# A change to a kernel

A Trainium2 kernel in raw Bass. Each change is traced through the code before it is run; then its result is given, and at the end why.

## The inputs

From the reference program:

~~~python
kernel_name = 'mk_gnn_preln_d4_gnn_r32_c42d46'
~~~

The reference program's inputs, by name, type and shape:

~~~text
x: float32 [3125, 64]
src: int32 [103125]
dst: int32 [103125]
edge_attr_16: float32 [103125, 16]
L0_gnn_W1l: float32 [64, 64]
L0_gnn_b1: float32 [64]
L0_gnn_W1r: float32 [64, 64]
L0_gnn_W2l: float32 [64, 64]
L0_gnn_b2: float32 [64]
L0_gnn_W2r: float32 [64, 64]
L0_gnn_W3l: float32 [64, 64]
L0_gnn_b3: float32 [64]
L0_gnn_W3r: float32 [64, 64]
L1_gnn_W_e: float32 [64, 16]
L1_gnn_b_e: float32 [64]
L1_gnn_eps: float32 [1]
L1_gnn_W1: float32 [128, 64]
L1_gnn_b1: float32 [128]
L1_gnn_gamma: float32 [128]
L1_gnn_beta: float32 [128]
L1_gnn_W2: float32 [64, 128]
L1_gnn_b2: float32 [64]
L2_gnn_W_l: float32 [64, 64]
L2_gnn_b_l: float32 [64]
L2_gnn_W_r: float32 [64, 64]
L2_gnn_b_r: float32 [64]
L2_gnn_W_e: float32 [16, 64]
L2_gnn_att: float32 [4, 16]
L2_gnn_bias: float32 [64]
L2_gnn_gamma: float32 [64]
L2_gnn_beta: float32 [64]
L3_gnn_attn_w: float32 [128]
~~~

## The kernel

This version passes the check below. Parts that the changes do not touch are left out, as marked.

~~~python
from contextlib import ExitStack
import concourse.bass as bass
from concourse import mybir
F32 = mybir.dt.float32
I32 = mybir.dt.int32
ALU = mybir.AluOpType
ACT = mybir.ActivationFunctionType
AX_X = mybir.AxisListType.X
PE_ENGINE = mybir.EngineType.PE
SP_ENGINE = mybir.EngineType.SP
P = 128
N, E, D, DE, HEADS = 3125, 103125, 64, 16, 4
D2 = 2 * D
NB = -(-N // P)
NPAD = NB * P
TAIL = N - (NB - 1) * P
NT = -(-E // P)
G, RING = 4, 4
BODY = G * RING
NQ = -(-(NT + NB - 1) // BODY) * BODY
ITERS = NQ // BODY
QB = -(-NQ // P) + (1 if NQ % P == 0 else 0)
QPAD = QB * P
HALO = P + 2
W = D + HEADS
PER_BANK = 512 // W
PASSES = 6
BIG = 1.0e38
EPS = 1e-5
GROUPS = [(4 * g, min(4, NB - 4 * g)) for g in range(-(-NB // 4))]
BANKS = [(k, PER_BANK * k, min(PER_BANK, NB - PER_BANK * k)) for k in range(-(-NB // PER_BANK))]
def build(nc, x, src_flat, dst_flat, attr_t, w_sage, b_sage, we1, w1t, b1, gamma1, beta1, eps1, w2t, b2,
          wlr, we2, att, bias2, gamma2, beta2, attn, out):
    with ExitStack() as ctx:
        def sb(name, shape, dt=F32):
            return ctx.enter_context(nc.sbuf_tensor(name, shape, dt))
        def sem(name):
            return ctx.enter_context(nc.semaphore(name))
        def dram(name, shape, dt=F32):
            return nc.dram_tensor(name, shape, dt, kind="Internal")
# ... lines 41 to 47 left out
        X = sb("X", [P, NB, D])
        C = sb("C", [P, NB, D2])
        CZ = sb("CZ", [P, 2 * NPAD])
        CT = CZ[:, 0:NPAD]
        ZT = CZ[:, NPAD:2 * NPAD]
        wk = CZ[:, 0:6 * QB * P].rearrange("p (k j e) -> p k j e", k=6, e=P)
        HT = sb("HT", [P, NPAD])
        XR = sb("XR", [P, NB + 1, D])
        AD = sb("AD", [P, NB + 1])
# ... lines 57 to 62 left out
        GB = sb("GB", [P, BODY, W])
        OH = sb("OH", [P, BODY, P])
        OT = sb("OT", [P, RING, G * P])
        MS = sb("MS", [P, BODY, W])
        MR = sb("MR", [P, BODY, W])
        AT = sb("AT", [DE + 1, BODY * P])
        LG = sb("LG", [P, QPAD, HEADS])
        tq = sb("tq", [P, HEADS, P * 2])
        flags = sb("flags", [P, 4, NQ])
        V = sb("V", [P, NQ])
        FW = sb("FW", [P, NQ])
        BW = sb("BW", [P, NQ])
# ... lines 75 to 84 left out
        CD = OH[:, :, :].rearrange("p a b -> p (a b)")[:, 0:2 * NT].rearrange("p (k t) -> p k t", k=2)
# ... lines 86 to 99 left out
        we2s = sb("we2s", [DE, D])
        att_s = sb("att_s", [P, D])
        attn_s = sb("attn_s", [P, D2])
        ps = ctx.enter_context(nc.psum_tensor("ps", [P, 8, 512], F32))
# ... lines 104 to 108 left out
        S = {n: sem(n) for n in names}
        class Own:
            def __init__(self, eng, s):
                self.eng, self.s, self.n = eng, s, 0
            def __call__(self, ins):
                self.n += 1
                ins.then_inc(self.s, 1)
                self.eng.wait_ge(self.s, self.n)
        own_dve, own_act = sem("own_dve"), sem("own_act")
        sqrt_no = [0]
        SHARED = ("staged", "gathered", "attr", "xg_stored", "xg_loaded", "table_ready", "table_stored", "sums_zeroed",
                  "sums_done", "slot_free", "onehot_ready", "tr", "tr_read", "mm", "mm_read", "bk", "bk_read")
        STAGES = {"tr": ["n0", "n1", "n2", "n3a", "n4a", "n4b"], "mm": ["n0", "n1", "n2", "n3a", "n3b", "n4a"],
                  "bk": ["n0", "n1", "n2", "n3b", "n4b"]}
        def gone(kind, s_):
            return len(GROUPS) * STAGES[kind].index(s_)
        class Named(dict):
            def __missing__(self, key):
                if key[0] in SHARED:
                    name = "_".join(map(str, key[:1] + key[2:]))
                    if name not in ring_sems:
                        ring_sems[name] = sem(name)
                    self[key] = ring_sems[name]
                else:
                    self[key] = sem("_".join(map(str, key)))
                return self[key]
        ring_sems = {}
        K, T = Named(), Named()
# ... lines 137 to 139 left out
        sp_went_on = sem("sp_went_on")
# ... lines 141 to 144 left out
        def acc_view(k, nb):
            return ps[:, k, 0:nb * W].rearrange("p (b w) -> p b w", w=W)
        def loads(engine, row, q0):
            top = [3 * 512 + (PER_BANK - 1) * W, NB * D, (NT - 1) * P, NB][row]
            return nc.values_load_multi_w_load_instructions(
                rows[0:1, row, bass.ds(q0, G)], engines=[engine], min_val=0, max_val=top,
                skip_runtime_bounds_check_because="clamped on the chip when the rows are made")[1]
        @block.sync
        def _(sp):
            sp.dma_start(halo_d[:, :], bass.AP(dst_flat.tensor, 0, [[P, NT], [1, HALO]])).then_inc(S["halo_made"], 16)
            for k, at in enumerate((1, P)):
                sp.dma_start(edge_i[0:1, k, :], bass.AP(dst_flat.tensor, at, [[P * NT, 1], [P, NT]])).then_inc(S["edges_loaded"], 16)
            sp.wait_ge(S["consts_set"], 1)
            sp.dma_start(X[:, 0:NB - 1, :], x[0:(NB - 1) * P, :].rearrange("(b p) d -> p b d", p=P)).then_inc(S["x_loaded"], 16)
# ... lines 159 to 168 left out
            sp.wait_ge(S["rows_stored"], 16)
            sp.dma_start(rows[0:1, :, :], bass.AP(pair_rows_d, 0, [[4 * QPAD, 1], [QPAD, 4], [1, QPAD]])).then_inc(S["rows_loaded"], 16)
            sp.wait_ge(S["flags_ready"], 1)
            for f in range(4):
                sp.dma_start(flags_d[f, :].rearrange("(j p e) -> p j e", p=P, e=P), wk[:, f, :, :]).then_inc(S["flags_stored"], 16)
            sp.wait_ge(S["flags_stored"], 64)
            for f in range(4):
                sp.dma_start(flags[:, f, :], flags_d[f, 0:P * NQ].rearrange("(r s) -> r s", r=P)).then_inc(S["flags_loaded"], 16)
            def store_table(p, cols):
                sp.wait_ge(K["table_ready", p], p + 1)
                sp.dma_start(tables[p][:, 0:D].rearrange("(b c) d -> c b d", c=P), cols[:, :, :]).then_inc(K["table_stored", p], 16)
            def stage(p, n, r):
                q0 = sp.snap(n * G)
                free, stored = sp.snap(n + 1 + p * (RING + ITERS * RING)), sp.snap(n + 1)
                sp.wait_ge(K["slot_free", p], free)
                if p >= 4:
                    sp.sem_inc(sp_went_on, 1)
                    sp.wait_ge(K["store_free", p], stored)
                sp.dma_start(idx[:, G * r:G * r + G], src_i[:, bass.ds(q0, G)]).then_inc(K["staged", p, r], 16)
            def load_attr(p, n, r):
                cols = loads(SP_ENGINE, 2, n * G)
                free = sp.snap(n + 1)
                sp.wait_ge(K["attr_free3"] if p == 3 else K["attr_free", p], free)
                sp.sem_inc(sp_went_on, 1)
                for j, col in enumerate(cols):
                    at = (G * r + j) * P
                    sp.dma_start(AT[0:DE, at:at + P], attr_t[:, bass.ds(col, P)]).then_inc(K["attr", p, r], 16)
            def gather_pass(p):
                with sp.Fori(0, ITERS) as i:
                    for r in range(RING):
                        stage(p, i * RING + r, r)
                        if p in (3, 4):
                            load_attr(p, i * RING + r, r)
            for p in range(3):
                store_table(p, C[:, :, D:D2])
                if p == 0:
                    sp.wait_ge(S["rows_loaded"], 16)
                    sp.wait_ge(S["pt_copied"], 2 * QB)
                gather_pass(p)
            store_table(3, C[:, :, D:D2])
            gather_pass(3)
            store_table(4, C[:, :, 0:D])
# ... lines 211 to 230 left out
            def weighted_sums(p, k):
                sp.wait_ge(K["store_free", p], RING + ITERS * RING)
                with sp.Fori(0, ITERS) as i:
                    for r in range(RING):
                        q0 = sp.snap((i * RING + r) * G)
                        sp.wait_ge(K["b_free", p], i * RING + r + 1)
                        sp.dma_start(GB[:, G * r:G * r + G, 0:D], gathered_d[k][:, bass.ds(q0, G), :]).then_inc(K["xg_loaded", p, r], 16)
            gather_pass(4)
            relayout_and_weigh(4, HEADS, 0)
# ... lines 240 to 250 left out
        def _(pool):
# ... lines 252 to 259 left out
            for p in range(PASSES):
                pool.wait_ge(K["table_stored", p], 16 * p + 16)
                with pool.Fori(0, ITERS) as i:
                    for r in range(RING):
                        pool.wait_ge(K["staged", p, r], 16 * i + 16 + 16 * ITERS * p)
                        pool.sem_inc(batches_begun, 1)
                        for j in range(G):
                            s = G * r + j
                            pool.indirect_dma_start(GB[:, s, 0:D], None, tables[p][:, 0:D],
                                                    bass.IndirectOffsetOnAxis(ap=idx[:, s:s + 1], axis=0)).then_inc(K["gathered", p, r], 16)
        @block.tensor
        def _(pe):
            def transposes(s_, C_in, src_of, wait_in):
                for g, (b0, nb) in enumerate(GROUPS):
                    pe.wait_ge(T["in_ready", s_], wait_in(g))
                    if g >= 2:
                        pe.wait_ge(T["tr_read", s_], g - 1 + gone("tr", s_))
                    for j in range(nb):
                        ins = nc.tensor.transpose(ps[0:C_in, 4 + g % 2, j * P:(j + 1) * P], src_of(b0 + j), ident[:, :])
                    ins.then_inc(T["tr", s_], 1)
            def products(s_, rows_out, lhsT, rhs, ready, ready_from=0):
                for g, (b0, nb) in enumerate(GROUPS):
                    pe.wait_ge(ready, g + 1 + ready_from)
                    if g >= 2:
                        pe.wait_ge(T["mm_read", s_], g - 1 + gone("mm", s_))
                    nc.tensor.matmul(ps[0:rows_out, 6 + g % 2, 0:nb * P], lhsT, rhs(b0 * P, (b0 + nb) * P),
                                     start=True, stop=True).then_inc(T["mm", s_], 1)
            def back(s_, C_in, src_of, ready, ready_from=0):
                for g, (b0, nb) in enumerate(GROUPS):
                    pe.wait_ge(ready, g + 1 + ready_from)
                    if g >= 2:
                        pe.wait_ge(T["bk_read", s_], g - 1 + gone("bk", s_))
                    for j in range(nb):
                        ins = nc.tensor.transpose(ps[:, g % 2, j * D:j * D + C_in], src_of((b0 + j) * P, (b0 + j + 1) * P),
                                                  ident[0:C_in, 0:C_in])
                    ins.then_inc(T["bk", s_], 1)
            def add_up(p, n, r, moving, width, free):
                for j, col in enumerate(loads(PE_ENGINE, 0, n * G)):
                    ins = nc.tensor.matmul(psf[:, bass.ds(col, width)], OH[:, G * r + j, :], moving[:, G * r + j, 0:width],
                                           start=False, stop=False, skip_group_check=True)
                ins.then_inc(free, 1)
            pe.wait_ge(S["ident_made"], 1)
            pe.wait_ge(S["edge_rows"], 1)
            for k in range(2):
                for c in range(2):
                    a, b = c * 512, min(NT, c * 512 + 512)
                    ins = nc.tensor.matmul(ps[:, 2 * k + c, 0:b - a], ones[0:1, :], edge_f[0:1, 2 + k, a:b], start=True, stop=True)
            ins.then_inc(S["edge_bc"], 1)
            pe.wait_ge(S["flags_ready"], 1)
            pe.wait_ge(S["cd_copied"], 1)
            for k in range(2):
                for j in range(QB):
                    n = k * QB + j
                    if n >= 4:
                        pe.wait_ge(S["pt_copied"], n - 3)
                    nc.tensor.transpose(ps[:, 4 + n % 4, 0:P], wk[:, 4 + k, j, :], ident[:, :]).then_inc(S["pt"], 1)
            pe.wait_ge(S["rows_loaded"], 16)
            pe.wait_ge(S["pt_copied"], 2 * QB)
            for p in range(3):
                pe.wait_ge(K["sums_zeroed", p], p + 1)
                with pe.Fori(0, ITERS) as i:
                    for r in range(RING):
                        pe.wait_ge(K["gathered", p, r], 16 * G * i + 16 * G + 16 * G * ITERS * p)
                        pe.wait_ge(K["onehot_ready", p], i * RING + r + 1 + p * ITERS * RING)
                        add_up(p, i * RING + r, r, GB, D + (p == 0), K["slot_free", p])
                nc.tensor.transpose(ps[:, 5, 0:P], ident[:, :], ident[:, :]).then_inc(K["sums_done", p], 1)
                s_ = f"n{p}"
                transposes(s_, P, lambda b: C[:, b, :], lambda g: 1)
# ... lines 328 to 332 left out
            def edge_terms3(n, r, i1):
                pe.wait_ge(K["attr", 3, r], 16 * G * i1)
                pe.wait_ge(K["ef_free3"], n + 1)
                for j in range(G):
                    ins = nc.tensor.matmul(ps[:, 4 + r, j * D:(j + 1) * D], AT[:, (G * r + j) * P:(G * r + j + 1) * P],
                                           we1s[:, :], start=True, stop=True)
                ins.then_inc(K["ef_ready3"], 1)
            pe.wait_ge(K["sums_zeroed", p], p + 1)
            with pe.Fori(0, ITERS) as i:
                for r in range(RING):
                    n = i * RING + r
                    edge_terms3(n, r, i + 1)
                    pe.wait_ge(K["onehot_ready", p], n + 1 + p * ITERS * RING)
                    pe.wait_ge(K["msg_ready3"], n + 1)
                    add_up(p, n, r, MR, D, K["onehot_free", p])
            nc.tensor.transpose(ps[:, 5, 0:P], ident[:, :], ident[:, :]).then_inc(K["sums_done", p], 1)
            transposes("n3a", D, lambda b: C[:, b, 0:D], lambda g: 1)
            products("n3a", P, w1s[:, :], lambda a, b: CT[0:D, a:b], T["tr_read", "n3a"], gone("tr", "n3a"))
            pe.wait_ge(bn_out, 1)
            products("n3b", D, w2s[:, :], lambda a, b: ZT[:, a:b], T["in_ready", "n3b"])
            back("n3b", D, lambda a, b: HT[0:D, a:b], T["mm_read", "n3b"], gone("mm", "n3b"))
            transposes("n4a", D, lambda b: C[:, b, D:D2], lambda g: 1)
            for g, (b0, nb) in enumerate(GROUPS):
                pe.wait_ge(T["tr_read", "n4a"], g + 1 + gone("tr", "n4a"))
                if g >= 2:
                    pe.wait_ge(T["mm_read", "n4a"], g - 1 + gone("mm", "n4a"))
                for j in range(nb):
                    ins = nc.tensor.matmul(ps[:, 6 + g % 2, j * P:(j + 1) * P], HT[0:D + 1, (b0 + j) * P:(b0 + j + 1) * P],
                                           wlrs[:, :], start=True, stop=True)
                ins.then_inc(T["mm", "n4a"], 1)
            def logits_pass(p):
                def turn(n, r):
                    pe.wait_ge(K["onehot_ready", p], n + 1 + p * ITERS * RING)
                    pe.wait_ge(K["tr_free", p], n + 1)
                    for j in range(G):
                        ins = nc.tensor.transpose(ps[:, r, j * P:(j + 1) * P], OH[:, G * r + j, :], ident[:, :])
                    ins.then_inc(K["tr_ready", p], 1)
                with pe.Fori(0, ITERS) as i:
                    for r in range(RING):
                        n = i * RING + r
                        turn(n, r)
                        pe.wait_ge(K["ot_ready", p], n + 1)
                        pe.wait_ge(K["g_free", p], n + 1)
                        if p == 4:
                            pe.wait_ge(K["attr", 4, r], 16 * G * i + 16 * G + 16 * G * ITERS)
                        for j, col in enumerate(loads(PE_ENGINE, 1 if p == 4 else 3, n * G)):
                            ot = OT[:, r, j * P:(j + 1) * P]
                            if p == 4:
                                nc.tensor.matmul(ps[:, 4 + r, j * D:(j + 1) * D], ot,
                                                 XR[:, :, :].rearrange("p b d -> p (b d)")[:, bass.ds(col, D)], start=True, stop=False)
                                ins = nc.tensor.matmul(ps[:, 4 + r, j * D:(j + 1) * D], AT[0:DE, (G * r + j) * P:(G * r + j + 1) * P],
                                                       we2s[:, :], start=False, stop=True)
                            else:
                                ins = nc.tensor.matmul(ps[:, 4 + r, j:j + 1], ot, AD[:, bass.ds(col, 1)], start=True, stop=True)
                        ins.then_inc(K["g_ready", p], 1)
            def relayout(p, H):
                pe.wait_ge(K["logits_done", p], 1)
                for j in range(QB):
                    if j >= 2:
                        pe.wait_ge(K["lt_copied", p], j - 1)
                    for h in range(H):
                        ins = nc.tensor.transpose(ps[:, j % 2, h * P:(h + 1) * P], LG[:, j * P:(j + 1) * P, h], ident[:, :])
                    ins.then_inc(K["lt", p], 1)
                for h in range(H):
                    for d in range(2):
                        n = 2 * h + d
                        pe.wait_ge(K["carry_t", p], n + 1)
                        nc.tensor.transpose(ps[0:1, 2, 0:P], car[:, 0:1], ident[:, :])
                        nc.tensor.transpose(ps[0:1, 2, P:2 * P], car[:, 1:2], ident[:, :]).then_inc(K["carry_row", p], 1)
                        pe.wait_ge(K["carry_t", p], n + 1)
                        pe.wait_ge(K["carry_back", p], 2 * n + 1)
                        nc.tensor.transpose(ps[:, 3, 0:1], crow[0:1, 1, :], ident[0:1, 0:1]).then_inc(K["carry_row", p], 1)
                        pe.wait_ge(K["carry_back", p], 2 * n + 2)
                for j in range(QB):
                    m = min(P, NQ - j * P)
                    pe.wait_ge(K["wt_loaded", p, j % 2], 16 * (j // 2) + 16)
                    if j >= 2:
                        pe.wait_ge(K["wt_copied", p], j - 1)
                    for h in range(H):
                        ins = nc.tensor.transpose(ps[:, j % 2, h * P:h * P + m], tq[0:m, h, (j % 2) * P:(j % 2 + 1) * P], ident[0:m, 0:m])
                    ins.then_inc(K["wt", p], 1)
            def weighted_sums(p, H):
                pe.wait_ge(K["sums_zeroed", p], p + 1)
                with pe.Fori(0, ITERS) as i:
                    for r in range(RING):
                        n = i * RING + r
                        pe.wait_ge(K["b_onehot_ready", p], n + 1)
                        pe.wait_ge(K["b_msg_ready", p], n + 1)
                        add_up(p, n, r, MS, D + H, K["b_free", p])
                nc.tensor.transpose(ps[:, 5, 0:P], ident[:, :], ident[:, :]).then_inc(K["sums_done", p], 1)
            logits_pass(4)
            relayout(4, HEADS)
# ... lines 425 to 431 left out
        def _(act):
            own = Own(act, own_act)
            def root():
                sqrt_no[0] += 1
            def sqrt_step(k, out_, in_):
                act.wait_ge(S["sqrt_in"], k)
                nc.scalar.activation(out_, in_, ACT.Sqrt).then_inc(S["sqrt_out"], 1)
            def read_tr(s_, rows_, dst):
                for g, (b0, nb) in enumerate(GROUPS):
                    act.wait_ge(T["tr", s_], g + 1 + gone("tr", s_))
                    nc.scalar.copy(dst[0:rows_, b0 * P:(b0 + nb) * P], ps[0:rows_, 4 + g % 2, 0:nb * P]).then_inc(T["tr_read", s_], 1)
            def read_mm(s_, rows_, dst, func, bias):
                for g, (b0, nb) in enumerate(GROUPS):
                    act.wait_ge(T["mm", s_], g + 1 + gone("mm", s_))
                    nc.scalar.activation(dst[0:rows_, b0 * P:(b0 + nb) * P], ps[0:rows_, 6 + g % 2, 0:nb * P], func,
                                         bias=bias).then_inc(T["mm_read", s_], 1)
            sqrt_step(1, st[:, 2, :], st[:, 1, :])
            for p in range(3):
                s_ = f"n{p}"
                read_tr(s_, P, CT)
                if p == 0:
                    act.wait_ge(S["weights_loaded"], 16 * 17)
                read_mm(s_, D, HT, ACT.Relu if p < 2 else ACT.Identity, bsage[:, p:p + 1])
            sqrt_step(2, st[:, 2, :], st[:, 1, :])
            with act.Fori(0, ITERS) as i:
                for r in range(RING):
                    n = i * RING + r
                    act.wait_ge(K["sum_ready3"], n + 1)
                    act.wait_ge(K["msg_free3"], n + 1)
                    nc.scalar.activation(MR[:, G * r:G * r + G, 0:D], MS[:, G * r:G * r + G, 0:D], ACT.Relu).then_inc(K["msg_ready3"], 1)
            read_tr("n3a", D, CT)
            read_mm("n3a", P, HT, ACT.Identity, v1s[:, 0:1])
            sqrt_step(3, bn[:, 2:3], bn[:, 1:2])
            act.wait_ge(bn_in, 1)
            for g, (b0, nb) in enumerate(GROUPS):
                ins = nc.scalar.activation(ZT[:, b0 * P:(b0 + nb) * P], HT[:, b0 * P:(b0 + nb) * P], ACT.Relu,
                                           bias=bn[:, 6:7], scale=bn[:, 5:6])
                if g == 0:
                    ins.then_inc(bn_out, 1)
                    act.wait_ge(bn_out, 1)
                    act.sem_inc(T["in_ready", "n3b"], 1)
                else:
                    ins.then_inc(T["in_ready", "n3b"], 1)
            act.wait_ge(T["in_ready", "n3b"], len(GROUPS))
            read_mm("n3b", D, HT, ACT.Identity, v2s[:, 0:1])
            sqrt_step(4, st[:, 2, :], st[:, 1, :])
            read_tr("n4a", D, HT)
            def logits_pass(p, k):
                act.sem_inc(K["store_free", p], RING)
                with act.Fori(0, ITERS) as i:
                    for r in range(RING):
                        n = i * RING + r
                        act.wait_ge(K["gathered", p, r], 16 * G * i + 16 * G + 16 * G * ITERS * p)
                        act.dma_start(gathered_d[k][:, bass.ds(n * G, G), :], GB[:, G * r:G * r + G, 0:D]).then_inc(K["xg_stored", p, r], 16)
                        act.wait_ge(K["tr_ready", p], n + 1)
                        act.wait_ge(K["ot_free", p], n + 1)
                        nc.scalar.copy(OT[:, r, :], ps[:, r, :]).then_inc(K["ot_ready", p], 1)
                        if r:
                            act.wait_ge(K["xg_stored", p, r - 1], 16 * i + 16 + 16 * ITERS * (p - 4))
                            act.sem_inc(K["store_free", p], 1)
                    act.wait_ge(K["xg_stored", p, RING - 1], 16 * i + 16 + 16 * ITERS * (p - 4))
                    act.sem_inc(K["store_free", p], 1)
            def weigh(p, H):
                for h in range(H):
                    act.wait_ge(K["scan_done", p], h + 1)
                    nc.scalar.activation(FW[:, :], BW[:, :], ACT.Exp).then_inc(K["ex_done", p], 1)
            logits_pass(4, 0)
            weigh(4, HEADS)
            for g, (b0, nb) in enumerate(GROUPS):
                act.wait_ge(T["tr", "n4b"], g + 1 + gone("tr", "n4b"))
                nc.scalar.activation(ZT[0:D, b0 * P:(b0 + nb) * P], ps[0:D, 4 + g % 2, 0:nb * P], ACT.Identity,
                                     bias=v2s[:, 1:2]).then_inc(T["tr_read", "n4b"], 1)
            sqrt_step(5, bn[0:D, 2:3], bn[0:D, 1:2])
            act.wait_ge(bn_in, 2)
            for g, (b0, nb) in enumerate(GROUPS):
                sl = slice(b0 * P, (b0 + nb) * P)
                own(nc.scalar.activation(CT[0:D, sl], ZT[0:D, sl], ACT.Identity, bias=bn[0:D, 6:7], scale=bn[0:D, 5:6]))
                own.n += 0
                act.sem_inc(T["affine", "n4b"], 1)
            for g, (b0, nb) in enumerate(GROUPS):
                sl = slice(b0 * P, (b0 + nb) * P)
                act.wait_ge(bn_out, 2 + g)
                nc.scalar.activation(CT[0:D, sl], ZT[0:D, sl], ACT.Gelu).then_inc(T["gelu", "n4b"], 1)
            sqrt_step(6, st[:, 2, :], st[:, 1, :])
# ... lines 516 to 518 left out
        def _(dve):
            own = Own(dve, own_dve)
            V_ = nc.vector
            def bc(ap, shape):
                return ap.to_broadcast(shape)
            own(V_.memset(X[:, :, :], 0.0))
# ... lines 525 to 546 left out
            for k in range(2):
                for c in range(2):
                    a, b = c * 512, min(NT, c * 512 + 512)
                    ins = V_.tensor_copy(CD[:, k, a:b], ps[:, 2 * k + c, 0:b - a])
            ins.then_inc(S["cd_copied"], 1)
            dve.wait_ge(S["cd_copied"], 1)
            for j in range(QB):
# ... lines 554 to 582 left out
            for k in range(2):
                for j in range(QB):
                    n = k * QB + j
                    dve.wait_ge(S["pt"], n + 1)
                    V_.tensor_copy((dloc if k == 0 else src_i)[:, j * P:(j + 1) * P], ps[:, 4 + n % 4, 0:P]).then_inc(S["pt_copied"], 1)
            dve.wait_ge(S["pt_copied"], 2 * QB)
            def rsqrt_from(var, y, t, k):
                dve.wait_ge(S["sqrt_out"], k)
                own(V_.reciprocal(y, y))
                own(V_.tensor_tensor(t, y, y, ALU.mult))
                own(V_.tensor_tensor(t, t, var, ALU.mult))
                own(V_.tensor_scalar(t, t, -0.5, 1.5, ALU.mult, ALU.add))
                own(V_.tensor_tensor(y, y, t, ALU.mult))
            def layer_norm_relu(k):
                scr = HT[:, 0:NB * D].rearrange("p (b d) -> p b d", d=D)
                H = C[:, :, D:D2]
# ... lines 599 to 608 left out
            def zero_sums(s):
                V_.memset(ps[:, 0:4, :], 0.0).then_inc(s, 1)
            def one_hot(n, r, free, ready, free_from=0):
                dve.wait_ge(free, n + 1 + free_from)
                V_.tensor_tensor(OH[:, G * r:G * r + G, :], bc(iota_f[:, 0:P].unsqueeze(1), [P, G, P]),
                                 bc(dloc[:, bass.ds(n * G, G)].unsqueeze(2), [P, G, P]), ALU.is_equal).then_inc(ready, 1)
            def batch_norm(rows_, zt, gamma, beta, k):
                b = bn[0:rows_, :]
                own(V_.tensor_reduce(b[:, 0:1], zt[0:rows_, 0:N], AX_X, ALU.add))
# ... lines 618 to 627 left out
            def finish_back(s_, add):
                for g, (b0, nb) in enumerate(GROUPS):
                    dve.wait_ge(T["bk", s_], g + 1 + gone("bk", s_))
                    src_ = ps[:, g % 2, 0:nb * D].rearrange("p (b d) -> p b d", d=D)
                    if add:
                        V_.tensor_tensor(X[:, b0:b0 + nb, :], X[:, b0:b0 + nb, :], src_, ALU.add).then_inc(T["bk_read", s_], 1)
                    else:
                        V_.tensor_copy(C[:, b0:b0 + nb, D:D2], src_).then_inc(T["bk_read", s_], 1)
                dve.wait_ge(T["bk_read", s_], len(GROUPS) + gone("bk", s_))
# ... lines 637 to 642 left out
                dve.sem_inc(K["slot_free", p], RING)
# ... lines 644 to 662 left out
            with dve.Fori(0, ITERS) as i:
                for r in range(RING):
                    n = i * RING + r
                    one_hot(n, r, K["onehot_free", p], K["onehot_ready", p])
                    dve.wait_ge(K["gathered", p, r], 16 * G * i + 16 * G + 16 * G * ITERS * p)
                    dve.wait_ge(K["ef_ready3"], n + 1)
                    V_.tensor_tensor(MS[:, G * r:G * r + G, 0:D], GB[:, G * r:G * r + G, 0:D],
                                     ps[:, 4 + r, 0:G * D].rearrange("p (g d) -> p g d", d=D), ALU.add).then_inc(K["sum_ready3"], 1)
                    dve.wait_ge(K["sum_ready3"], n + 1)
                    dve.sem_inc(K["slot_free", p], 1)
                    dve.sem_inc(K["ef_free3"], 1)
                    dve.sem_inc(K["attr_free3"], 1)
                    dve.wait_ge(K["onehot_free", p], n + 1)
                    dve.sem_inc(K["msg_free3"], 1)
            dve.wait_ge(K["sums_done", p], p + 1)
            own(V_.tensor_scalar(eps_s[:, :], eps_s[:, :], 1.0, None, ALU.add))
            for k, b0, nb in BANKS:
                own(V_.scalar_tensor_tensor(C[:, b0:b0 + nb, 0:D], C[:, b0:b0 + nb, D:D2], eps_s[:, 0:1],
                                            acc_view(k, nb)[:, :, 0:D], ALU.mult, ALU.add))
            dve.sem_inc(T["in_ready", "n3a"], 1)
            dve.wait_ge(T["mm_read", "n3a"], len(GROUPS) + gone("mm", "n3a"))
            batch_norm(P, HT, v1s[:, 1:2], v1s[:, 2:3], 3)
            finish_back("n3b", True)
            layer_norm_relu(4)
            own(V_.memset(HT[D:D + 1, :], 1.0))
            dve.sem_inc(T["in_ready", "n4a"], 1)
            for g, (b0, nb) in enumerate(GROUPS):
                dve.wait_ge(T["mm", "n4a"], g + 1 + gone("mm", "n4a"))
                both = ps[:, 6 + g % 2, 0:nb * P].rearrange("p (b c) -> p b c", c=P)
                own(V_.tensor_copy(C[:, b0:b0 + nb, 0:D], both[:, :, 0:D]))
                V_.tensor_copy(XR[:, b0:b0 + nb, :], both[:, :, D:D2]).then_inc(T["mm_read", "n4a"], 1)
            dve.wait_ge(T["mm_read", "n4a"], len(GROUPS) + gone("mm", "n4a"))
            def credits(p):
                for s in ("slot_free", "onehot_free", "attr_free", "tr_free", "ot_free", "g_free"):
                    dve.sem_inc(K[s, p], RING)
            def logits_pass(p):
                dve.sem_inc(K["table_ready", p], 1)
                credits(p)
                with dve.Fori(0, ITERS) as i:
                    for r in range(RING):
                        n = i * RING + r
                        one_hot(n, r, K["onehot_free", p], K["onehot_ready", p])
                        dve.wait_ge(K["gathered", p, r], 16 * G * i + 16 * G + 16 * G * ITERS * p)
                        dve.wait_ge(K["g_ready", p], n + 1)
                        rows_ = slice(G * r, G * r + G)
                        m = 4 * i * RING + 4 * r
                        if p == 4:
                            V_.tensor_tensor(MS[:, rows_, 0:D], GB[:, rows_, 0:D],
                                             ps[:, 4 + r, 0:G * D].rearrange("p (g d) -> p g d", d=D), ALU.add).then_inc(K["own_loop", p], 1)
                            dve.wait_ge(K["own_loop", p], m + 1)
                            V_.scalar_tensor_tensor(MR[:, rows_, 0:D], MS[:, rows_, 0:D], 0.2, MS[:, rows_, 0:D], ALU.mult,
                                                    ALU.max).then_inc(K["own_loop", p], 1)
                            dve.wait_ge(K["own_loop", p], m + 2)
                            V_.tensor_tensor(MS[:, rows_, 0:D], MR[:, rows_, 0:D], bc(att_s[:, :].unsqueeze(1), [P, G, D]),
                                             ALU.mult).then_inc(K["own_loop", p], 1)
                            dve.wait_ge(K["own_loop", p], m + 3)
                            V_.tensor_reduce(LG[:, bass.ds(n * G, G), :],
                                             MS[:, rows_, 0:D].rearrange("p g (h c) -> p g h c", h=HEADS), AX_X, ALU.add).then_inc(K["own_loop", p], 1)
                            dve.wait_ge(K["own_loop", p], m + 4)
                        else:
                            V_.tensor_tensor(MS[:, rows_, 0:D], GB[:, rows_, 0:D], bc(attn_s[:, 0:D].unsqueeze(1), [P, G, D]),
                                             ALU.mult).then_inc(K["own_loop", p], 1)
                            dve.wait_ge(K["own_loop", p], m + 1)
                            V_.tensor_reduce(MR[:, rows_, 0], MS[:, rows_, 0:D], AX_X, ALU.add).then_inc(K["own_loop", p], 1)
                            dve.wait_ge(K["own_loop", p], m + 2)
                            V_.tensor_tensor(MR[:, rows_, 1], MR[:, rows_, 0], ps[:, 4 + r, 0:G], ALU.add).then_inc(K["own_loop", p], 1)
                            dve.wait_ge(K["own_loop", p], m + 3)
                            V_.scalar_tensor_tensor(LG[:, bass.ds(n * G, G), 0], MR[:, rows_, 1], 0.01, MR[:, rows_, 1], ALU.mult,
                                                    ALU.max).then_inc(K["own_loop", p], 1)
                            dve.wait_ge(K["own_loop", p], m + 4)
                        for s in ("slot_free", "onehot_free", "attr_free", "tr_free", "ot_free", "g_free"):
                            dve.sem_inc(K[s, p], 1)
                dve.sem_inc(K["logits_done", p], 1)
            def softmax(p, H):
                for j in range(QB):
                    dve.wait_ge(K["lt", p], j + 1)
                    if j >= 2:
                        dve.wait_ge(K["lt_stored", p, j % 2], 16 * (j // 2))
                    V_.tensor_copy(tq[:, 0:H, (j % 2) * P:(j % 2 + 1) * P],
                                   ps[:, j % 2, 0:H * P].rearrange("p (h e) -> p h e", h=H)).then_inc(K["lt_copied", p], 1)
                if p == 4:
                    dve.wait_ge(S["flags_loaded"], 64)
                    for f in (2, 3):
                        own(V_.tensor_reduce(car[:, f:f + 1], flags[:, f, :], AX_X, ALU.min))
                own(V_.memset(crow[0:1, :, :], -BIG))
                n = 0
                for h in range(H):
                    dve.wait_ge(K["lt_loaded", p], 16 * h + 16)
                    own(V_.tensor_tensor(V[:, :], V[:, :], flags[:, 0, :], ALU.mult))
                    own(V_.tensor_tensor(V[:, :], V[:, :], flags[:, 1, :], ALU.add))
                    for d, buf in ((0, FW), (1, BW)):
                        step = slice(None, None, -1 if d else 1)
                        if d == 0 and h:
                            dve.wait_ge(K["wt_stored", p], 16 * h)
                        own(V_.tensor_tensor_scan(buf[:, step], flags[:, 2 + d, step], V[:, step], -BIG, ALU.add, ALU.max))
                        own(V_.tensor_copy(car[:, 0:1], buf[:, 0:1] if d else buf[:, NQ - 1:NQ]))
                        own(V_.tensor_copy(car[:, 1:2], car[:, 2 + d:3 + d]))
                        dve.sem_inc(K["carry_t", p], 1)
                        dve.wait_ge(K["carry_row", p], 2 * n + 1)
                        own(V_.tensor_copy(crow[0:1, 2:4, :], ps[0:1, 2, 0:2 * P].rearrange("p (a b) -> p a b", a=2)))
                        own(V_.tensor_tensor_scan(crow[0:1, 0, step], crow[0:1, 3, step], crow[0:1, 2, step], -BIG, ALU.add, ALU.max))
                        if d:
                            own(V_.memset(crow[0:1, 1, P - 1:P], -BIG))
                            own(V_.tensor_copy(crow[0:1, 1, 0:P - 1], crow[0:1, 0, 1:P]))
                        else:
                            own(V_.memset(crow[0:1, 1, 0:1], -BIG))
                            own(V_.tensor_copy(crow[0:1, 1, 1:P], crow[0:1, 0, 0:P - 1]))
                        dve.sem_inc(K["carry_back", p], 1)
                        dve.wait_ge(K["carry_row", p], 2 * n + 2)
                        own(V_.tensor_copy(car[:, 0:1], ps[:, 3, 0:1]))
                        dve.sem_inc(K["carry_back", p], 1)
                        own(V_.tensor_tensor_scan(buf[:, step], flags[:, 2 + d, step], V[:, step], car[:, 0:1], ALU.add, ALU.max))
                        n += 1
                    own(V_.tensor_tensor(FW[:, :], FW[:, :], BW[:, :], ALU.max))
                    own(V_.tensor_tensor(BW[:, :], V[:, :], FW[:, :], ALU.subtract))
                    dve.sem_inc(K["scan_done", p], 1)
                    dve.wait_ge(K["ex_done", p], h + 1)
                for j in range(QB):
                    m = min(P, NQ - j * P)
                    dve.wait_ge(K["wt", p], j + 1)
                    V_.tensor_copy(LG[:, j * P:j * P + m, 0:H].rearrange("p q h -> p h q"),
                                   ps[:, j % 2, 0:H * P].rearrange("p (h e) -> p h e", h=H)[:, :, 0:m]).then_inc(K["wt_copied", p], 1)
                dve.wait_ge(K["wt_copied", p], QB)
            def weighted_sums(p, H):
                zero_sums(K["sums_zeroed", p])
                dve.sem_inc(K["b_free", p], RING)
                with dve.Fori(0, ITERS) as i:
                    for r in range(RING):
                        n = i * RING + r
                        one_hot(n, r, K["b_free", p], K["b_onehot_ready", p])
                        dve.wait_ge(K["xg_loaded", p, r], 16 * i + 16 + 16 * ITERS * (p - 4))
                        rows_ = slice(G * r, G * r + G)
                        wts = LG[:, bass.ds(n * G, G), 0:H]
                        V_.tensor_copy(MS[:, rows_, D:D + H], wts)
                        V_.tensor_tensor(MS[:, rows_, 0:D].rearrange("p g (h c) -> p g h c", h=H),
                                         GB[:, rows_, 0:D].rearrange("p g (h c) -> p g h c", h=H),
                                         bc(wts.unsqueeze(3), [P, G, H, D // H]), ALU.mult).then_inc(K["b_msg_ready", p], 1)
                dve.wait_ge(K["sums_done", p], p + 1)
            logits_pass(4)
# ... lines 802 to 835 left out
def kernel(**inputs):
# ... lines 837 to 848 left out
    col = lambda a: np.ascontiguousarray(a.reshape(-1, 1))
# ... lines 850 to 866 left out
    args = [nc.dram_tensor(k, a.shape, mb.dt.from_np(a.dtype), kind="ExternalInput").ap() for k, a in arrays.items()]
    args.append(nc.dram_tensor("out_x", (N, D), F32, kind="ExternalOutput").ap())
# ... lines 869 to 872 left out
~~~

## The check

Each version is built for the chip and then run in the instruction-level simulator with its race detector on. The run must end, and the outputs must be finite and agree with the reference within bounds. A version can fail by a data race, a semaphore race, a deadlock, NaN or inf, wrong values, a read of memory that it has not written, or a refusal by the build. The simulator fills memory that was never written with NaN and refuses most reads of bytes that still belong to an earlier tile.

## Change 1, to the kernel above

~~~diff
--- before.py
+++ after.py
@@ -187,9 +187,10 @@
                 sp.dma_start(idx[:, G * r:G * r + G], src_i[:, bass.ds(q0, G)]).then_inc(K["staged", p, r], 16)
             def load_attr(p, n, r):
                 cols = loads(SP_ENGINE, 2, n * G)
-                free = sp.snap(n + 1)
-                sp.wait_ge(K["attr_free3"] if p == 3 else K["attr_free", p], free)
-                sp.sem_inc(sp_went_on, 1)
+                if p == 3:
+                    free = sp.snap(n + 1)
+                    sp.wait_ge(K["attr_free3"], free)
+                    sp.sem_inc(sp_went_on, 1)
                 for j, col in enumerate(cols):
                     at = (G * r + j) * P
                     sp.dma_start(AT[0:DE, at:at + P], attr_t[:, bass.ds(col, P)]).then_inc(K["attr", p, r], 16)
@@ -361,30 +362,39 @@
                                            wlrs[:, :], start=True, stop=True)
                 ins.then_inc(T["mm", "n4a"], 1)
             def logits_pass(p):
+                col_row = 1 if p == 4 else 3
                 def turn(n, r):
                     pe.wait_ge(K["onehot_ready", p], n + 1 + p * ITERS * RING)
-                    pe.wait_ge(K["tr_free", p], n + 1)
                     for j in range(G):
                         ins = nc.tensor.transpose(ps[:, r, j * P:(j + 1) * P], OH[:, G * r + j, :], ident[:, :])
                     ins.then_inc(K["tr_ready", p], 1)
-                with pe.Fori(0, ITERS) as i:
-                    for r in range(RING):
-                        n = i * RING + r
-                        turn(n, r)
-                        pe.wait_ge(K["ot_ready", p], n + 1)
-                        pe.wait_ge(K["g_free", p], n + 1)
+                def terms(n, r, i):
+                    cols = loads(PE_ENGINE, col_row, n * G)
+                    if p == 4:
+                        pe.wait_ge(K["attr", 4, r], 16 * G * i + 16 * G + 16 * G * ITERS)
+                        for j in range(G):
+                            nc.tensor.matmul(ps[:, 4 + r, j * D:(j + 1) * D], AT[0:DE, (G * r + j) * P:(G * r + j + 1) * P],
+                                             we2s[:, :], start=True, stop=False, skip_group_check=True)
+                    pe.wait_ge(K["ot_ready", p], n + 1)
+                    for j, col in enumerate(cols):
+                        ot = OT[:, r, j * P:(j + 1) * P]
                         if p == 4:
-                            pe.wait_ge(K["attr", 4, r], 16 * G * i + 16 * G + 16 * G * ITERS)
-                        for j, col in enumerate(loads(PE_ENGINE, 1 if p == 4 else 3, n * G)):
-                            ot = OT[:, r, j * P:(j + 1) * P]
-                            if p == 4:
-                                nc.tensor.matmul(ps[:, 4 + r, j * D:(j + 1) * D], ot,
-                                                 XR[:, :, :].rearrange("p b d -> p (b d)")[:, bass.ds(col, D)], start=True, stop=False)
-                                ins = nc.tensor.matmul(ps[:, 4 + r, j * D:(j + 1) * D], AT[0:DE, (G * r + j) * P:(G * r + j + 1) * P],
-                                                       we2s[:, :], start=False, stop=True)
-                            else:
-                                ins = nc.tensor.matmul(ps[:, 4 + r, j:j + 1], ot, AD[:, bass.ds(col, 1)], start=True, stop=True)
-                        ins.then_inc(K["g_ready", p], 1)
+                            ins = nc.tensor.matmul(ps[:, 4 + r, j * D:(j + 1) * D], ot,
+                                                   XR[:, :, :].rearrange("p b d -> p (b d)")[:, bass.ds(col, D)],
+                                                   start=False, stop=True, skip_group_check=True)
+                        else:
+                            ins = nc.tensor.matmul(ps[:, 4 + r, j:j + 1], ot, AD[:, bass.ds(col, 1)], start=True, stop=True)
+                    ins.then_inc(K["g_ready", p], 1)
+                turn(0, 0)
+                with pe.Fori(0, ITERS - 1) as i:
+                    for r in range(RING):
+                        turn(i * RING + r + 1, (r + 1) % RING)
+                        terms(i * RING + r, r, i)
+                for r in range(RING):
+                    n = (ITERS - 1) * RING + r
+                    if r + 1 < RING:
+                        turn(n + 1, r + 1)
+                    terms(n, r, ITERS - 1)
             def relayout(p, H):
                 pe.wait_ge(K["logits_done", p], 1)
                 for j in range(QB):
@@ -484,7 +494,6 @@
                         act.wait_ge(K["gathered", p, r], 16 * G * i + 16 * G + 16 * G * ITERS * p)
                         act.dma_start(gathered_d[k][:, bass.ds(n * G, G), :], GB[:, G * r:G * r + G, 0:D]).then_inc(K["xg_stored", p, r], 16)
                         act.wait_ge(K["tr_ready", p], n + 1)
-                        act.wait_ge(K["ot_free", p], n + 1)
                         nc.scalar.copy(OT[:, r, :], ps[:, r, :]).then_inc(K["ot_ready", p], 1)
                         if r:
                             act.wait_ge(K["xg_stored", p, r - 1], 16 * i + 16 + 16 * ITERS * (p - 4))
@@ -693,46 +702,45 @@
                 V_.tensor_copy(XR[:, b0:b0 + nb, :], both[:, :, D:D2]).then_inc(T["mm_read", "n4a"], 1)
             dve.wait_ge(T["mm_read", "n4a"], len(GROUPS) + gone("mm", "n4a"))
             def credits(p):
-                for s in ("slot_free", "onehot_free", "attr_free", "tr_free", "ot_free", "g_free"):
-                    dve.sem_inc(K[s, p], RING)
+                dve.sem_inc(K["slot_free", p], RING)
             def logits_pass(p):
                 dve.sem_inc(K["table_ready", p], 1)
                 credits(p)
                 with dve.Fori(0, ITERS) as i:
                     for r in range(RING):
                         n = i * RING + r
-                        one_hot(n, r, K["onehot_free", p], K["onehot_ready", p])
-                        dve.wait_ge(K["gathered", p, r], 16 * G * i + 16 * G + 16 * G * ITERS * p)
-                        dve.wait_ge(K["g_ready", p], n + 1)
-                        rows_ = slice(G * r, G * r + G)
-                        m = 4 * i * RING + 4 * r
-                        if p == 4:
-                            V_.tensor_tensor(MS[:, rows_, 0:D], GB[:, rows_, 0:D],
-                                             ps[:, 4 + r, 0:G * D].rearrange("p (g d) -> p g d", d=D), ALU.add).then_inc(K["own_loop", p], 1)
-                            dve.wait_ge(K["own_loop", p], m + 1)
-                            V_.scalar_tensor_tensor(MR[:, rows_, 0:D], MS[:, rows_, 0:D], 0.2, MS[:, rows_, 0:D], ALU.mult,
-                                                    ALU.max).then_inc(K["own_loop", p], 1)
-                            dve.wait_ge(K["own_loop", p], m + 2)
-                            V_.tensor_tensor(MS[:, rows_, 0:D], MR[:, rows_, 0:D], bc(att_s[:, :].unsqueeze(1), [P, G, D]),
-                                             ALU.mult).then_inc(K["own_loop", p], 1)
-                            dve.wait_ge(K["own_loop", p], m + 3)
-                            V_.tensor_reduce(LG[:, bass.ds(n * G, G), :],
-                                             MS[:, rows_, 0:D].rearrange("p g (h c) -> p g h c", h=HEADS), AX_X, ALU.add).then_inc(K["own_loop", p], 1)
-                            dve.wait_ge(K["own_loop", p], m + 4)
-                        else:
-                            V_.tensor_tensor(MS[:, rows_, 0:D], GB[:, rows_, 0:D], bc(attn_s[:, 0:D].unsqueeze(1), [P, G, D]),
-                                             ALU.mult).then_inc(K["own_loop", p], 1)
-                            dve.wait_ge(K["own_loop", p], m + 1)
-                            V_.tensor_reduce(MR[:, rows_, 0], MS[:, rows_, 0:D], AX_X, ALU.add).then_inc(K["own_loop", p], 1)
-                            dve.wait_ge(K["own_loop", p], m + 2)
-                            V_.tensor_tensor(MR[:, rows_, 1], MR[:, rows_, 0], ps[:, 4 + r, 0:G], ALU.add).then_inc(K["own_loop", p], 1)
-                            dve.wait_ge(K["own_loop", p], m + 3)
-                            V_.scalar_tensor_tensor(LG[:, bass.ds(n * G, G), 0], MR[:, rows_, 1], 0.01, MR[:, rows_, 1], ALU.mult,
-                                                    ALU.max).then_inc(K["own_loop", p], 1)
-                            dve.wait_ge(K["own_loop", p], m + 4)
-                        for s in ("slot_free", "onehot_free", "attr_free", "tr_free", "ot_free", "g_free"):
-                            dve.sem_inc(K[s, p], 1)
+                        one_hot(n, r, K["slot_free", p], K["onehot_ready", p], p * (RING + ITERS * RING))
+                        if r % 2:
+                            for r2 in (r - 1, r):
+                                logits(p, i, i * RING + r2, r2)
                 dve.sem_inc(K["logits_done", p], 1)
+            def logits(p, i, n, r):
+                dve.wait_ge(K["gathered", p, r], 16 * G * i + 16 * G + 16 * G * ITERS * p)
+                dve.wait_ge(K["g_ready", p], n + 1)
+                rows_ = slice(G * r, G * r + G)
+                m = 3 * n
+                if p == 4:
+                    V_.tensor_tensor(MS[:, rows_, 0:D], GB[:, rows_, 0:D],
+                                     ps[:, 4 + r, 0:G * D].rearrange("p (g d) -> p g d", d=D), ALU.add).then_inc(K["own_loop", p], 1)
+                    dve.wait_ge(K["own_loop", p], m + 1)
+                    V_.scalar_tensor_tensor(MR[:, rows_, 0:D], MS[:, rows_, 0:D], 0.2, MS[:, rows_, 0:D], ALU.mult,
+                                            ALU.max).then_inc(K["own_loop", p], 1)
+                    dve.wait_ge(K["own_loop", p], m + 2)
+                    V_.tensor_tensor(MS[:, rows_, 0:D], MR[:, rows_, 0:D], bc(att_s[:, :].unsqueeze(1), [P, G, D]),
+                                     ALU.mult).then_inc(K["own_loop", p], 1)
+                    dve.wait_ge(K["own_loop", p], m + 3)
+                    V_.tensor_reduce(LG[:, bass.ds(n * G, G), :],
+                                     MS[:, rows_, 0:D].rearrange("p g (h c) -> p g h c", h=HEADS), AX_X, ALU.add).then_inc(K["slot_free", p], 1)
+                else:
+                    V_.tensor_tensor(MS[:, rows_, 0:D], GB[:, rows_, 0:D], bc(attn_s[:, 0:D].unsqueeze(1), [P, G, D]),
+                                     ALU.mult).then_inc(K["own_loop", p], 1)
+                    dve.wait_ge(K["own_loop", p], m + 1)
+                    V_.tensor_reduce(MR[:, rows_, 0], MS[:, rows_, 0:D], AX_X, ALU.add).then_inc(K["own_loop", p], 1)
+                    dve.wait_ge(K["own_loop", p], m + 2)
+                    V_.tensor_tensor(MR[:, rows_, 1], MR[:, rows_, 0], ps[:, 4 + r, 0:G], ALU.add).then_inc(K["own_loop", p], 1)
+                    dve.wait_ge(K["own_loop", p], m + 3)
+                    V_.scalar_tensor_tensor(LG[:, bass.ds(n * G, G), 0], MR[:, rows_, 1], 0.01, MR[:, rows_, 1], ALU.mult,
+                                            ALU.max).then_inc(K["slot_free", p], 1)
             def softmax(p, H):
                 for j in range(QB):
                     dve.wait_ge(K["lt", p], j + 1)
~~~

### Trace

1. Hunks in order.
 - SP `load_attr`: the `attr_free` wait and the `sp_went_on` increment stay only for `p == 3`. Touches `AT` slots and semaphore `attr`.
 - PE `logits_pass`: drops the `tr_free` and `g_free` waits. It issues the attribute matmul first (`start=True, stop=False`) and the `OT` matmul second. `turn(n + 1)` is moved ahead of `terms(n)`, with `turn(0, 0)` before the loop and the last iteration peeled. Touches PSUM banks 0-3 (`tr`) and 4-7 (terms).
 - ACT `logits_pass`: drops the `ot_free` wait before the copy to `OT[:, r, :]`.
 - DVE `credits`: only `slot_free` is credited.
 - DVE `logits_pass`: `one_hot` waits `slot_free` with offset `p * (RING + ITERS * RING)`; the arithmetic moves to `logits`, called in pairs when `r % 2`. The last operation now increments `slot_free`; `own_loop` counts 3 per step.

2. Constants. `NB` = 25, `NT` = 806, `NQ` = ceil(830/16)*16 = 832, `ITERS` = 52, `RING` = 4, so 208 steps per pass. 832 = 6.5*128, so `QB` = 7. `slot_free` and `onehot_ready` are in `SHARED`: one semaphore each over all passes, with offsets 212p and 208p. At p = 4 the offsets are 848 and 832.

3. SP: is `AT` slot r free without `attr_free` at p = 4? `stage(p, n, r)` runs just before on SP with `sp.wait_ge(K["slot_free", p], free)`, `free` = n+1+848. At n = 4 that is 853: 848, plus 4 credits, plus one completed `logits` step 0. Step 0 waited `g_ready` ≥ 1, which follows every matmul that reads `AT` slot 0. At n = 207 it needs step 203. The DMA is issued after that wait, so the overwrite is ordered. The four first trips follow the credits, which come after pass 3's `sums_done`. Closed by the wait in `stage`.

4. `OH`, the `tr` banks, `OT` and the term banks without their own credits: `one_hot(n)` waits step n-4's final DVE operation. That step needed `g_ready` n-3, hence the `terms` of step n-4, hence `ot_ready` n-3 (ACT's copy of bank r done), hence the transposes that read `OH` slot r. `turn(n)` waits `onehot_ready`, so bank r and `OH` slot r are free. ACT's copy to `OT` slot r waits `tr_ready` n+1, later still. The attribute matmul of step n is issued on PE after `turn(n)`, so bank 4+r, read by DVE in step n-4, is free as well. Closed by the `slot_free` wait inside `one_hot`.

5. New accumulation order: the attribute matmuls for j = 0..3 use `start=True` in one bank, on columns j*64. The later `start=True` clears the bits of the whole bank × quadrant. Then the `OT` matmuls without start would overwrite the columns of j = 0..2 instead of adding, if the flag lowers to `first_mm` as the Trainium skill's PSUM page describes it: a second `first_mm` in one bank × quadrant clears the first group's bits. In the old order each group was finished before the next start. After j = 3 starts, columns 0-191 have clear bits, columns 192-255 set. `OT` on j = 0 finds a clear bit and overwrites the attribute term. So only j = 3 keeps its sum; this is a candidate for wrong values, if the run gets as far as the output comparison.

6. Order between DVE and PE, first trips at p = 4. DVE's program: r = 0 issues `one_hot(0)`; r = 1 issues `one_hot(1)`, then `logits` 0, then `logits` 1; r = 2 issues `one_hot(2)`; r = 3 issues `one_hot(3)`, `logits` 2, `logits` 3.
 PE's program: `turn(0, 0)`; r = 0: `turn(1)`, `terms(0)`; r = 1: `turn(2)`, `terms(1)`.
 Values: `one_hot(0)` and `one_hot(1)` wait `slot_free` ≥ 849 and 850, met by credits up to 852. `onehot_ready` goes to 834. `turn(0)` waits 833 and `turn(1)` waits 834: both met. ACT copies, `ot_ready` = 1, `terms(0)` gives `g_ready` = 1. DVE's `logits` 0 waits `g_ready` ≥ 1: met.

7. Next: can `turn(2)` go? It waits `pe.wait_ge(K["onehot_ready", p], n + 1 + p * ITERS * RING)` = 835. The increment to 835 is that of `one_hot(2)`, at r = 2 on DVE, after `logits` 1 in DVE's program. `logits` 1 begins with `dve.wait_ge(K["gathered", p, r], ...)`, met by Pool, then `dve.wait_ge(K["g_ready", p], n + 1)` = 2. `g_ready` 2 comes from `terms(1)`, which PE issues after `turn(2)`. So PE waits for `one_hot(2)`, DVE waits for `terms(1)`, and each stands behind the other's wait in its own queue.

8. Could another increment break it? `g_ready` is keyed by p, outside `SHARED`, and increments only in `terms`. `onehot_ready` is shared, but the printed waits in passes 0-3 count 208 each, and p = 4 starts at exactly 832; a surplus would already let `turn(0)` read `OH` before it was made in the version that passes. Parts of passes 0-2 on DVE are left out; nothing printed adds one. Waits on an engine's queue hold what follows, so `one_hot(2)` cannot overtake. Even-odd pairing makes a lookahead of one enough for step 0 but not for step 1. The cycle is the same on every schedule.

9. Remaining places. `logits_done` is a sequencer increment issued with the last LG reduction not waited for. PE reads columns 816-831 only in the j = 6 transpose, behind `lt_copied` ≥ 5, from later DVE copies in a strict FIFO; earlier transposes read columns below 768. `own_loop`: m = 3n, three increments per step, waits m+1 to m+3, consistent. `logits` is defined before `logits_pass(4)` is called, so the name resolves. `skip_group_check=True` keeps the group check quiet about the interleaved groups.

10. Weighing. The bank-wide clear of step 5 would spoil values, but those are compared only when a run ends. The stall of steps 6-7 is met at step 1 of pass 4, on every schedule, with PE at `turn(2)` and DVE at `logits` 1. The other engines then stop behind them. Forecast: the run hangs in the first logits pass.

Verdict before the run: it deadlocks (chance of passing: 3 in 100).

### Result

The version deadlocked.

~~~text
DeadlockException: Deadlock detected!
simulate(): machine quiescent with 15 timeline(s) still parked — deadlock:
  Core 0: DVE waits for PE, PE waits for DVE.
  The program has branches, so an instruction said to be still to come may never run.
  Core 0: DVE is stuck at I-4974 (TensorTensor, kernel.py:723): g_ready_4 (Sem195) is 1 and must be >= 2. PE I-2607 (Matmult, kernel.py:382) adds 1 on each pass of its loop, and PE is stuck in that loop at I-2611; 7 more instructions would add to it.
  Core 0: PE is stuck at I-2611 (Matmult, kernel.py:369): onehot_ready (Sem178) is 834 and must be >= 835. DVE I-4926 (TensorTensor, kernel.py:622) adds 1 on each pass of its loop, and DVE is stuck in that loop at I-4974; 7 more instructions would add to it.
  Core 0: SP is stuck at I-484 (EventSemaphore, just before kernel
~~~

## Trying a fix

Step 7: PE's `onehot_ready` stays 834 below 835 in `turn(2)`, DVE's `g_ready_4` 1 below 2 in `logits` 1. PE must finish both `terms` of a DVE pair before the next pair's `turn`. Step 5's bank-wide clear hides behind this; only j = 0 may start.

~~~diff
--- before.py
+++ after.py
@@ -375,5 +375,5 @@
                         for j in range(G):
                             nc.tensor.matmul(ps[:, 4 + r, j * D:(j + 1) * D], AT[0:DE, (G * r + j) * P:(G * r + j + 1) * P],
-                                             we2s[:, :], start=True, stop=False, skip_group_check=True)
+                                             we2s[:, :], start=(j == 0), stop=False, skip_group_check=True)
                     pe.wait_ge(K["ot_ready", p], n + 1)
                     for j, col in enumerate(cols):
@@ -386,14 +386,10 @@
                             ins = nc.tensor.matmul(ps[:, 4 + r, j:j + 1], ot, AD[:, bass.ds(col, 1)], start=True, stop=True)
                     ins.then_inc(K["g_ready", p], 1)
-                turn(0, 0)
-                with pe.Fori(0, ITERS - 1) as i:
-                    for r in range(RING):
-                        turn(i * RING + r + 1, (r + 1) % RING)
-                        terms(i * RING + r, r, i)
-                for r in range(RING):
-                    n = (ITERS - 1) * RING + r
-                    if r + 1 < RING:
-                        turn(n + 1, r + 1)
-                    terms(n, r, ITERS - 1)
+                with pe.Fori(0, ITERS) as i:
+                    for r in range(RING):
+                        turn(i * RING + r, r)
+                        if r % 2:
+                            for r2 in (r - 1, r):
+                                terms(i * RING + r2, r2, i)
             def relayout(p, H):
                 pe.wait_ge(K["logits_done", p], 1)
~~~

Each pair now runs `one_hot` twice, `turn` twice, `terms` twice, `logits` twice, so no wait needs work queued behind its partner. RING = 4 is even, and counts stay 208. The j = 0 start clears the bank; j = 1 to 3 overwrite, and all four `OT` products add. Remaining risks are how the simulator models that clear, and the unwaited last `LG` reduction of step 9. Both look sound, so a pass is likely. Chance of passing: 85 in 100.

The patched version passed the check.

The pass confirms that the cycle is gone; the patched version was not run on a chip. The patch cures the fault. It gives up `turn` ahead of the earlier `terms` at every second step, as `turn(2)` ahead of `terms(1)`; `turn(1)` still precedes `terms(0)`. "PE must finish both `terms`" holds only while DVE keeps its pairs: a `one_hot` issued one step ahead on DVE would also serve. The `start=(j == 0)` hunk was not tested alone.

## Why change 1 failed

The rule comes from the code: a wait holds everything behind it in its engine's queue, so the program orders of two engines that feed each other must close no cycle: neither engine may stand at a wait whose increment lies, in the other's queue, behind a wait that only work behind the first wait can meet. Before the change both engines took one step at a time: `one_hot(n)`, `turn(n)`, `terms(n)`, `logits` n. A chip would hang too: the waits are semaphore waits in each engine's instruction stream, and the Trainium skill's hang guide lists unsatisfiable waits as a cause.

The trace in hindsight. The forecast was right, and steps 6 and 7 decided it.

Step 8 leaned partly on left-out lines of passes 0 to 2; the semaphore values in the message settle that no surplus existed. Step 5's suspected second fault, the four `start=True` matmuls opened in one bank before the additions, was executed once, in `terms(0)`, as `g_ready_4` at 1 shows. The output comparison was never reached with it in place, so no result shows its effect. The patched version lacks it, since only the matmul of j = 0 starts and the one clear comes before all four columns' writes. It passed with both hunks together, which agrees with step 5's reading of the flag but does not test it.

To carry over. When one engine's loop is changed to look a step ahead, write out both queues until the pattern of both loops repeats and the first credits are spent, and check that the partner engine issues the looked-ahead increment before its own wait on the earlier step.
